# A change to a kernel

A Trainium2 kernel in raw Bass. Each change is traced through the code before it is run; then its result is given, and at the end why.

## The inputs

From the reference program:

~~~python
kernel_name = 'mk_perceiver_d1_seqx_r2_c8b27d'
~~~

The reference program's inputs, by name, type and shape:

~~~text
x: float32 [1, 512, 512]
ctx_1024: float32 [1, 8192, 512]
fside_BxSxS2_0: float32 [1, 512, 8192]
L0_xattn_Wq: float32 [512, 512]
L0_xattn_bq: float32 [512]
L0_xattn_Wk: float32 [512, 512]
L0_xattn_bk: float32 [512]
L0_xattn_Wv: float32 [512, 512]
L0_xattn_bv: float32 [512]
L0_xattn_beta_risk: float32 []
L0_xattn_beta_prio: float32 []
L0_xattn_beta_impl: float32 []
L0_attn_W_qkv: float32 [1536, 512]
L0_attn_b_qkv: float32 [1536]
L0_ffn_gate_w: float32 [8, 512]
L0_ffn_experts_gate_up: float32 [8, 1408, 512]
L0_ffn_experts_down: float32 [8, 512, 704]
L0_ffn_shared_gate_w: float32 [1408, 512]
L0_ffn_shared_up_w: float32 [1408, 512]
L0_ffn_shared_down_w: float32 [512, 1408]
L0_ffn_shared_expert_gate_w: float32 [1, 512]
~~~

## The kernel

This version passes the check below. Parts that the changes do not touch are left out, as marked.

~~~python
import itertools
from contextlib import ExitStack
import concourse.bass as bass
from concourse import mybir
F32 = mybir.dt.float32
F32R = mybir.dt.float32r
ALU = mybir.AluOpType
ACT = mybir.ActivationFunctionType
AX_X = mybir.AxisListType.X
P = 128
D = 512
S = 512
T = 8192
KC = D // P
ST = S // P
CT = T // P
U = 4
E = 8
NI = 704
SH = 11
CH = 3
WIDE = (256, 256, 192)
HALF = NI - 5 * P
MORE = 7
NU = E + MORE
RAW = 6
EPS = 1e-5
SCALE = float(D) ** -0.5
NEG = -1.0e30
HL = 3
LATE = 4 * KC
LATE_FROM = 16
EARLY = 48
GROUP = 4
# ... lines 35 to 41 stand in the diff
CREDIT = 3
def perceiver_layer(nc, x_in, stream1, ctx_in, wq_in, wk_in, wv_in, wqkv_in, gate_in, shared_in, up_in,
                    up_last_in, down_in,
                    cols_in, bv_in, bqkv_in, betas_in, out):
    with ExitStack() as scope:
        KB = 1024
        base = 16512
        def at(name, shape, dt, kb):
            return nc.alloc_sbuf_tensor_at(name, shape, dt, offset=base + int(kb * KB))
        def sem(name):
            return scope.enter_context(nc.semaphore(name))
        x = at("x", [P, ST, D], F32, 0)
        ident = at("ident", [P, P], F32, 8)
        ones = at("ones", [P, P], F32, 8.5)
        causal = at("causal", [P, P], F32, 9)
        lower = at("lower", [P, E * E], F32, 9.5)
        gate = at("gate", [P, KC, E + 1], F32, 9.75)
        cols = at("cols", [P, 20], F32, 10)
        stats = at("stats", [P, ST, 6], F32, 10.125)
        mv = at("mv", [P, ST, 2], F32, 10.25)
        std = at("std", [P, ST], F32, 10.3125)
        rstd = at("rstd", [P, ST], F32, 10.34375)
        beta = at("beta", [P, 1], F32, 10.375)
        mcol = at("mcol", [P, ST], F32, 10.40625)
        nbias = at("nbias", [P, ST], F32, 10.4375)
        rowsum = at("rowsum", [P, ST], F32, 10.46875)
        rinv = at("rinv", [P, ST], F32, 10.5)
        betas = at("betas", [P, 3], F32, 10.53125)
        lg = at("lg", [P, ST, E + 1], F32, 10.5625)
        ex = at("ex", [P, ST, E + 1], F32, 10.75)
        wn = at("wn", [P, ST, E], F32, 11)
        rank = at("rank", [P, ST, E], F32, 11.25)
        info_all = at("info_all", [P, NU, 2], F32, 11.5)
        row32 = at("row32", [P, 2, ST], F32, 11.75)
        row_of = at("row_of", [P, 2, ST], mybir.dt.int32, 11.78125)
        weight_of = at("weight_of", [P, 2, ST], F32, 11.8125)
        first_row = at("first_row", [P, E], F32, 11.84375)
        extra_row = at("extra_row", [P, E], F32, 11.875)
        kept32 = at("kept32", [P, 2, ST], F32, 11.90625)
        kept_of = at("kept_of", [P, 2, ST], mybir.dt.int32, 11.9375)
        gate_col = at("gate_col", [P, ST], F32, 10.90625)
# ... lines 83 to 88 left out
        ring1 = at("ring1", [P, U, 2, D], F32, 32)
        ring2 = at("ring2", [P, R2, 2, D], F32, 48)
        c_hi = at("c_hi", [P, 2, D], F32R, 68)
        c_lo = at("c_lo", [P, 2, D], F32R, 72)
        d_hi = [at(f"d_hi{s}", [P, 2, D], F32R, kb) for s, kb in enumerate((64, 12))]
        d_lo = [at(f"d_lo{s}", [P, 2, D], F32R, kb) for s, kb in enumerate((20, 24))]
        p32 = [at(f"p32{s}", [P, 2, S], F32, kb) for s, kb in enumerate((32, 40))]
        p_hi = [at(f"p_hi{s}", [P, 2, S], F32R, kb) for s, kb in enumerate((36, 44))]
        p_lo = [at(f"p_lo{s}", [P, 2, S], F32R, kb) for s, kb in enumerate((16, 68))]
        expsum = at("expsum", [P, 2, S], F32, 72)
        att = at("att", [P, CT, S], F32, 76)
        qb = at("qb", [P, S], F32, 204)
        factor = at("factor", [P, S], F32, 204)
        wq_hi = at("wq_hi", [P, KC, D], F32R, 76)
        wq_lo = at("wq_lo", [P, KC, D], F32R, 84)
        wk_hi = at("wk_hi", [P, KC, D], F32R, 92)
        wk_lo = at("wk_lo", [P, KC, D], F32R, 100)
        wq = at("wq", [P, KC, D], F32, 116)
        wk = at("wk", [P, KC, D], F32, 124)
        ln_a = at("ln_a", [P, ST, D], F32, 132)
        lna_hi = at("lna_hi", [P, KC, S], F32R, 140)
        lna_lo = at("lna_lo", [P, KC, S], F32R, 148)
        q_hi = at("q_hi", [P, KC, S], F32R, 164)
        q_lo = at("q_lo", [P, KC, S], F32R, 172)
        bv_b = at("bv_b", [P, D], F32, 194)
        diag_a = at("diag_a", [P, ST, P], F32, 64)
        late = at("late", [P, LATE, D], F32, 76)
        late_h = at("late_h", [P, LATE, D], F32R, 108)
        late_l = at("late_l", [P, LATE, D], F32R, 140)
        ln = at("ln", [P, ST, D], F32, 174)
        lnT_hi = at("lnT_hi", [P, KC, S], F32R, 182)
        lnT_lo = at("lnT_lo", [P, KC, S], F32R, 64)
        cT_hi = at("cT_hi", [P, KC, S], F32R, 190)
        cT_lo = at("cT_lo", [P, KC, S], F32R, 56)
        aq_hi = at("aq_hi", [P, KC, S], F32R, 12)
        aq_lo = at("aq_lo", [P, KC, S], F32R, 56)
        ak_hi = at("ak_hi", [P, KC, S], F32R, 20)
        ak_lo = at("ak_lo", [P, KC, S], F32R, 190)
        v32 = at("v32", [P, 2, D], F32, 28)
        v_hi = at("v_hi", [P, ST, D], F32R, 32)
        v_lo = at("v_lo", [P, ST, D], F32R, 48)
        probs = at("probs", [P, ST, S], F32, 40)
        pT_hi = at("pT_hi", [P, ST, S], F32R, 64)
        pT_lo = at("pT_lo", [P, ST, S], F32R, 56)
        bqkv_b = at("bqkv_b", [P, D], F32, 198)
        w_hi = [at(f"w_hi{s}", [P, 3, D], F32R, 12 + 12 * s) for s in range(HL)]
        w_lo = [at(f"w_lo{s}", [P, 3, D], F32R, 18 + 12 * s) for s in range(HL)]
        h_hi = at("h_hi", [P, 2, S], F32R, 48)
        h_lo = at("h_lo", [P, 2, S], F32R, 52)
        gated = at("gated", [P, 2, S], F32, 56)
        hid32 = at("hid32", [P, 2, S], F32, 60)
        raw = at("raw", [P, RAW, 3, D], F32, 72)
        raw_u = [at(f"raw_u{c}", [P, KC, 2 * WIDE[c]], F32, kb) for c, kb in enumerate((108, 116, 124))]
        raw_d = [at(f"raw_d{c}", [P, 2, D], F32, kb) for c, kb in enumerate((130, 134, 138))]
        wu_hi = [at(f"wu_hi{c}", [P, KC, 2 * WIDE[c]], F32R, kb) for c, kb in enumerate((142, 72, 90))]
        wu_lo = [at(f"wu_lo{c}", [P, KC, 2 * WIDE[c]], F32R, kb) for c, kb in enumerate((198, 80, 102))]
        wd_hi = [at(f"wd_hi{c}", [P, 2, D], F32R, kb) for c, kb in enumerate((96, 42, 16))]
        wd_lo = [at(f"wd_lo{c}", [P, 2, D], F32R, kb) for c, kb in enumerate((36, 12, 20))]
        rows_n = at("rows_n", [P, ST, D], F32, 152)
        y_hi = at("y_hi", [P, D], F32R, 168)
        y_lo = at("y_lo", [P, D], F32R, 170)
        xgn = at("xgn", [P, D], F32, 174)
        y_out = at("y_out", [P, D], F32, 172)
        met = at("met", [P, 2, ST, D], F32, 152)
        back = at("back", [P, S], F32R, 178)
        xg_hi = at("xg_hi", [P, KC, P], F32R, 180)
        xg_lo = at("xg_lo", [P, KC, P], F32R, 190)
        l_hi = at("l_hi", [P, KC, S], F32R, 182)
        l_lo = at("l_lo", [P, KC, S], F32R, 190)
        gated_e = at("gated_e", [P, CH, 2 * P], F32, 56)
        hid_e = at("hid_e", [P, CH, 2 * P], F32, 60)
        hh_e = at("hh_e", [P, CH, 2 * P], F32R, 48)
        hl_e = at("hl_e", [P, CH, 2 * P], F32R, 52)
        cmp_gt = at("cmp_gt", [P, ST, E * E], F32, 64)
        cmp_ge = at("cmp_ge", [P, ST, E * E], F32, 65)
        token_row = at("token_row", [P, S], F32, 66)
        slot_row = at("slot_row", [P, P], F32, 68)
        chosen = at("chosen", [P, 2, ST, E], F32, 68.5)
        carried = at("carried", [P, 2, ST, E], F32, 68.75)
        in_extra = at("in_extra", [P, ST, E], F32, 69)
        row_by = at("row_by", [P, ST, E], F32, 69.125)
        which_e = at("which_e", [P, MORE, E], F32, 69.25)
        hot = at("hot", [P, MORE, CH, E], F32, 69.5)
        token_col = at("token_col", [P, ST], F32, 71)
        counts = at("counts", [P, (ST + 1) * E], F32, 151)
        over = at("over", [P, CH, E], F32, 151.1875)
        extra_of = at("extra_of", [P, E], F32, 151.28125)
# ... lines 176 to 179 left out
        which = at("which", [P, MORE], mybir.dt.int32, 151.6875)
# ... lines 181 to 193 left out
        before = at("before", [P, P], mybir.dt.bfloat16, 204)
# ... lines 195 to 200 left out
        ps = scope.enter_context(nc.psum_tensor("ps", [P, 8, 512], F32))
# ... lines 202 to 229 left out
        qk2_lo_ready, v_hi_ready, v_lo_ready, pT_lo_ready = sem("qk2_lo_ready"), sem("v_hi_ready"), sem("v_lo_ready"), sem("pT_lo_ready")
        scale_ready, logitT_psum, lgT_ready = sem("scale_ready"), sem("logitT_psum"), sem("lgT_ready")
        sc_psum, nbias_ready, probs_ready, pT_psum, pT_ready, y_psum = sem("sc_psum"), sem("nbias_ready"), sem("probs_ready"), sem("pT_psum"), sem("pT_ready"), sem("y_psum")
# ... lines 233 to 351 left out
        def _(pool):
            steps = [0]
            def step(ins):
                steps[0] += 1
                ins.then_inc(pool_step, 1)
                pool.wait_ge(pool_step, steps[0])
            step(pool.memset(ident[:, :], 0.0))
            step(pool.affine_select(out=ident[:, :], in_=ident[:, :], compare_op=ALU.not_equal, fill=1.0,
                                    base=0, pattern=[[-1, P]], channel_multiplier=1))
            step(pool.memset(ones[:, :], 1.0))
            step(pool.memset(causal[:, :], 0.0))
            step(pool.affine_select(out=causal[:, :], in_=causal[:, :], compare_op=ALU.is_ge, fill=NEG,
# ... lines 364 to 447 left out
        def _(act):
# ... lines 449 to 454 left out
            def root(n, i, st):
                act.wait_ge(var_ready, (n - 1) * ST + i + 1)
                act.activation(std[:, st:st + 1], mv[:, st, 1:2], ACT.Sqrt).then_inc(std_ready, 1)
# ... lines 458 to 465 left out
            root(1, 0, 0)
            root(1, 1, 1)
            wq_high(0)
            evacuate_lnT(1, 0, 0, lna_hi, 4)
            root(1, 2, 2)
            wq_high(1)
            evacuate_lnT(1, 1, 1, lna_hi, 4)
            root(1, 3, 3)
# ... lines 474 to 490 left out
            for d in range(KC):
                act.wait_ge(qk_psum, d + 1)
                act.activation(qk_hi[:, d, :], ps[:, 4 + d, :], ACT.Copy, scale=SCALE).then_inc(qkhi_ready, 1)
# ... lines 494 to 561 left out
            def normal(n, i, st):
                act.wait_ge(scale_ready, (n - 2) * ST + i + 1)
                to = ln[:, st, :] if n == 2 else rows_n[:, st, 0:D]
                act.activation(to, x[:, st, :], ACT.Identity, scale=rstd[:, st:st + 1],
                               bias=nmr[:, st:st + 1]).then_inc(ln_ready, 1)
            for st in range(ST):
                root(2, st, st)
                if st >= 1:
                    evacuate_lnT(2, st - 1, st - 1, lnT_hi, 4)
                normal(2, st, st)
# ... lines 572 to 579 left out
            def exponentials(n, i):
                w = (i + 1) * P
                act.wait_ge(nbias_ready, n + 1)
                act.activation(probs[:, i, 0:w], ps[:, 4 + i, 0:w], ACT.Exp, bias=nbias[:, i:i + 1], scale=SCALE,
                               accum_out=rowsum[:, i:i + 1]).then_inc(probs_ready, 1)
            def evacuate_pT(n, i):
                w = (i + 1) * P
                act.wait_ge(pT_psum, n + 1)
                act.activation(pT_hi[:, i, 0:w], ps[:, i, 0:w], ACT.Copy).then_inc(pT_ready, 1)
            def shared_high(n):
                slot, w = n % RAW, n % HL
                act.wait_ge(down_done, n + (1 - HL + CREDIT))
                act.wait_ge(raw_full[slot], 16 * (n // RAW + 1))
                act.activation(w_hi[w][:, 0:2, :], raw[:, slot, 0:2, :], ACT.Copy).then_inc(whi_ready, 1)
                act.activation(w_hi[w][:, 2, :], raw[:, slot, 2, :], ACT.Copy).then_inc(down_hi_ready, 1)
# ... lines 595 to 611 left out
                act.wait_ge(y_psum_e, u * CH + CH)
                if not first:
                    act.wait_ge(y_stored, u * 16)
                act.activation(y_out[:, :], ps[:, 2, :], ACT.Copy).then_inc(y_ready, 1)
            def output_high(u, n):
                act.wait_ge(y_psum_e, u * CH + CH)
                act.wait_ge(info_read, n + 1)
                act.activation(y_hi[:, :], ps[:, 2, :], ACT.Copy, scale=info_s[:, 1:2]).then_inc(y_hi_ready, 1)
            def gathered_high(u, bank=6):
                act.wait_ge(turned_psum, u + 1)
                act.activation(xg_hi[:, :, :].rearrange("p k c -> p (k c)"), ps[:, bank, :],
                               ACT.Copy).then_inc(xg_hi_ready, 1)
            def unit(u, first=False, second=False, last=False):
                silu_e(u, 0)
                down_high(u, 1)
                if last:
                    output_high(u - 1, 0)
                elif not first:
                    keep(u - 1, first=second)
                if not last:
                    up_high(u + 1, 0)
                silu_e(u, 1)
                hidden_high(u, 0, last)
                if not first:
                    act.wait_ge(y_psum_e, u * CH)
                down_high(u, 2)
                silu_e(u, 2)
                hidden_high(u, 1, last)
                if not last:
                    gathered_high(u + 1)
                    up_high(u + 1, 1)
                    hidden_high(u, 2)
                    up_high(u + 1, 2)
                    act.wait_ge(y_psum_e, u * CH + 1)
                    down_high(u + 1, 0)
                else:
                    hidden_high(u, 2, last)
                    output_high(u, 1)
            for n, i in enumerate(DOWN):
                exponentials(n, i)
                if 1 <= n < ST - 1:
# ... lines 653 to 671 stand in the diff
            act.activation(lgT[0:E + 1, :], ps[0:E + 1, 4, :], ACT.Copy).then_inc(lgT_ready, 1)
            act.wait_ge(logit_ready, 1)
            act.activation(ex[:, :, 0:E], lg[:, :, 0:E], ACT.Exp).then_inc(gexp_ready, 1)
            act.activation(ex[:, :, E], lg[:, :, E], ACT.Exp, scale=-1.0).then_inc(gexp_ready, 1)
            for n in range(SH):
                silu(n)
                if n + 2 < SH:
                    shared_high(n + 2)
                if n == SH - 5:
                    up_high(0, 0)
                if n == SH - 3:
                    act.wait_ge(down_lo_ready, 8)
                    up_high(0, 1)
                if n == SH - 2:
                    act.wait_ge(down_lo_ready, 10)
                    up_high(0, 2)
            gathered_high(0, bank=1)
            act.wait_ge(down_lo_ready, 11)
            down_high(0, 0)
            act.wait_ge(down_done, 9 + CREDIT)
            unit(0, first=True)
            act.wait_ge(more_ready, 1)
            unit(1, second=True)
            final = act.value_load(more[0:1, 0:1], min_val=0, max_val=MORE) + (E - 1)
            with act.Fori(2, final) as e:
                unit(e)
            unit(final, last=True)
            act.wait_ge(met_rest, 16 * (ST - 2))
            for st in range(ST // 2, ST):
                act.activation(met[:, 1, st, :], met[:, 1, st, :], ACT.Copy, scale=weight_of[:, 1, st:st + 1]).then_inc(met_step, 1)
            act.wait_ge(added, 2 * ST + 2 + 2)
            act.dma_start(out[P:2 * P, :], x[:, 1, :]).then_inc(out_stored, 16)
            act.wait_ge(added, 2 * ST + 2 + 4)
            act.dma_start(out[3 * P:S, 0:D // 2], x[:, 3, 0:D // 2]).then_inc(out_stored, 16)
        @block.tensor
        def _(pe):
            pe.sem_inc(s_psum, 2)
            pe.sem_inc(pv_done, 2)
            pe.sem_inc(down_done, CREDIT)
            def turn_ln(n, i, st, src, bank):
                pe.wait_ge(ln_ready, (n - 1) * ST + i + 1)
                for k in range(KC):
                    mm = pe.transpose(ps[:, bank + st, k * P:(k + 1) * P], src[:, st, k * P:(k + 1) * P],
                                      ident[:, :])
# ... lines 716 to 731 left out
            def keep_warm(n, bank):
                for _ in range(n):
                    pe.matmul(ps[:, bank, 0:P], ones[:, :], ident[:, :], start=True, stop=True)
# ... lines 735 to 787 left out
            def turn_maximum(tiles, bank):
                pe.wait_ge(max_done, tiles + 1)
                for q in range(ST):
                    mm = pe.transpose(ps[:, bank, q * P:(q + 1) * P], runmax[:, q * P:(q + 1) * P], ident[:, :])
# ... lines 792 to 839 left out
            pe.wait_ge(summed, CT // 2 + 2)
            for st in range(ST):
                for t in range(2):
                    mm = pe.matmul(ps[:, 3, st:st + 1], expsum[:, t, st * P:(st + 1) * P], ones[:, 0:1],
                                   start=(t == 0), stop=(t == 1))
            mm.then_inc(sum_psum, 1)
            pe.wait_ge(late_lo, LATE)
            pe.wait_ge(cT_even, KC // 2)
            pe.wait_ge(cT_odd, KC // 2)
            def out_high(st):
                for k in range(KC):
                    a = cT_hi[:, k, st * P:(st + 1) * P]
                    pe.matmul(ps[:, st, :], a, late_h[:, 3 * KC + k, :], start=(k == 0), stop=False)
                    pe.matmul(ps[:, st, :], a, late_l[:, 3 * KC + k, :], start=False, stop=False)
            def out_low(st):
                pe.wait_ge(cT_lo_ready, KC)
                for k in range(KC):
                    mm = pe.matmul(ps[:, st, :], cT_lo[:, k, st * P:(st + 1) * P], late_h[:, 3 * KC + k, :],
                                   start=False, stop=(k == KC - 1))
                mm.then_inc(o_psum, 1)
            out_high(0)
            for st in range(ST):
                if st + 1 < ST:
                    if st + 1 == ST - 1:
                        pe.wait_ge(sum_read, 1)
                    out_high(st + 1)
                if st == ST - 2:
                    turn_ln(2, 0, 0, ln, 4)
                out_low(st)
            def value(st):
                pe.wait_ge(lnT_ready, ST + st + 1)
                pe.wait_ge(lnT_lo_ready, ST + st + 1)
                split_product(st, D, lambda k: both(lnT_hi, lnT_lo, k, st * P, (st + 1) * P),
                              lambda k: both(late_h, late_l, 3 * k + 2, 0, D), KC).then_inc(qkv_psum, 1)
            for st in range(1, ST):
                turn_ln(2, st, st, ln, 4)
                value(st - 1)
            value(ST - 1)
            for j in range(2 * KC):
                if j >= KC:
                    pe.wait_ge(v_ready, j - KC + 1)
# ... lines 881 to 886 stand in the diff
                    if n == 0:
                        pe.wait_ge(qk2_lo_ready, KC + k + 1)
                    pe.matmul(ps[:, 4 + i, 0:w], aq_hi[:, k, cut], ak_hi[:, k, 0:w], start=(k == 0), stop=False)
# ... lines 890 to 908 stand in the diff
            def side_high(n, part, bank, cols, opening):
                for k in range(KC):
                    for w in (w_hi, w_lo):
                        pe.matmul(ps[:, bank, cols], w[n][:, part, k * P:(k + 1) * P], l_hi[:, k, cols],
                                  start=(opening and k == 0 and w is w_hi), stop=False, skip_group_check=True)
            def side_begun(n, part, bank):
                pe.wait_ge(whi_ready, n + 1)
                pe.wait_ge(wlo_ready, n + 1)
                pe.wait_ge(lnT_ready, 2 * ST + 2)
                side_high(n, part, bank, first_half, True)
            def side_ended(n, part, bank, done):
                side_high(n, part, bank, second_half, False)
                for k in range(KC):
                    mm = pe.matmul(ps[:, bank, :], w_hi[n][:, part, k * P:(k + 1) * P], l_lo[:, k, :],
                                   start=False, stop=(k == KC - 1), skip_group_check=True)
                mm.then_inc(done, 1)
            keep_warm(WARM3[0], 0)
            turn_ln(3, 0, DOWN[0], rows_n, 4)
            keep_warm(WARM3[1], 0)
            turn_ln(3, 1, DOWN[1], rows_n, 4)
            keep_warm(WARM3[2], 0)
            side_begun(0, 0, 0)
            turn_ln(3, 2, DOWN[2], rows_n, 4)
            side_begun(0, 1, 2)
            turn_ln(3, 3, DOWN[3], rows_n, 4)
            side_begun(1, 0, 1)
            side_begun(1, 1, 3)
            pe.wait_ge(lnT_lo_ready, 3 * ST)
            logit_rows = ps[0:E + 1, 4, :]
            for k in range(KC):
                pe.matmul(logit_rows, gate_hi[:, k, :], l_hi[:, k, :], start=(k == 0), stop=False)
                pe.matmul(logit_rows, gate_hi[:, k, :], l_lo[:, k, :], start=False, stop=False)
                mm = pe.matmul(logit_rows, gate_lo[:, k, :], l_hi[:, k, :], start=False, stop=(k == KC - 1))
            mm.then_inc(logitT_psum, 1)
            def turn_logits():
                pe.wait_ge(lgT_ready, 1)
                for st in range(ST):
                    mm = pe.transpose(ps[:, 4, 16 * st:16 * st + E + 1], lgT[0:E + 1, st * P:(st + 1) * P],
                                      ident[0:E + 1, 0:E + 1])
                mm.then_inc(logit_psum, 1)
            def wait_split(n):
# ... lines 950 to 978 left out
            def turn_hidden(u, c, last=False):
                pe.wait_ge(prod_e_done, u * CH + (c + 1))
                for t in range(2):
                    mm = pe.transpose(turned_hidden(c, last)[:, t * P:(t + 1) * P], hid_e[:, c, t * P:(t + 1) * P],
                                      ident[:, :])
                mm.then_inc(hT_psum, 1)
            def down(u, c):
# ... lines 986 to 990 left out
                for t in range(2 if c < 2 else 1):
                    hi, lo = (h[:, c, t * P:(t + 1) * P] for h in (hh_e, hl_e))
                    for i, (a, b) in enumerate(((hi, wd_hi), (hi, wd_lo), (lo, wd_hi))):
# ... lines 994 to 998 left out
            def turn_gathered(u, bank=6):
                pe.wait_ge(xg_full, u * 16 + 16)
                for k in range(KC):
                    mm = pe.transpose(ps[:, bank, k * P:(k + 1) * P], xgn[:, k * P:(k + 1) * P], ident[:, :])
# ... lines 1003 to 1075 left out
        def _(dve):
            steps = [0]
            def step(ins):
                steps[0] += 1
                ins.then_inc(dve_step, 1)
                dve.wait_ge(dve_step, steps[0])
# ... lines 1082 to 1085 left out
            def normalize(n, i, st, to):
                dve.wait_ge(std_ready, (n - 1) * ST + i + 1)
                step(dve.reciprocal(rstd[:, st:st + 1], std[:, st:st + 1]))
                dve.tensor_scalar(to[:, st, :], x[:, st, :], mv[:, st, 0:1], rstd[:, st:st + 1],
                                  ALU.subtract, ALU.mult).then_inc(ln_ready, 1)
# ... lines 1091 to 1108 left out
            step(dve.tensor_tensor(mcol[:, :], cols[:, 0:4], cols[:, 4:8], ALU.mult))
            step(dve.tensor_reduce(nbias[:, 0:1], mcol[:, :], AX_X, ALU.add))
# ... lines 1111 to 1118 left out
            step(dve.tensor_scalar(qb[:, :], ps[:, 0, :], cols[:, 4:5], nbias[:, 0:1], ALU.mult, ALU.add))
            for e in range(1, KC):
                ins = dve.scalar_tensor_tensor(out=qb[:, :], in0=ps[:, e, :], scalar=cols[:, 4 + e:5 + e], in1=qb[:, :],
                                               op0=ALU.mult, op1=ALU.add)
# ... lines 1123 to 1125 left out
            for d in range(KC):
                dve.wait_ge(qkhi_ready, d + 1)
                dve.scalar_tensor_tensor(out=qk_lo[:, d, :], in0=ps[:, 4 + d, :], scalar=SCALE,
                                         in1=qk_hi[:, d, :].bitcast(F32), op0=ALU.mult,
# ... lines 1130 to 1135 left out
            def scored(g, s):
                dve.wait_ge(s_psum, g * U + (s + 1 + 2))
                dve.scalar_tensor_tensor(out=att[:, g * U + s, :], in0=ring1[:, s, 1, :], scalar=beta[:, 0:1],
                                         in1=ps[:, s, :], op0=ALU.mult, op1=ALU.add).then_inc(att_ready, 1)
# ... lines 1140 to 1143 left out
            def shift_columns(n, bank, diag):
                dve.wait_ge(maxT_psum, n)
                step(dve.tensor_reduce(mcol[:, :], ps[:, bank, :].rearrange("p (q c) -> p q c", q=ST), AX_X, ALU.max))
                if n == 1:
                    step(dve.tensor_scalar(nbias[:, :], ps[:, 6, 0:ST], SCALE, None, ALU.mult))
                step(dve.tensor_tensor(rowsum[:, :], mcol[:, :], nbias[:, :], ALU.add))
                step(dve.tensor_tensor(mcol[:, :], nbias[:, :], rowsum[:, :], ALU.subtract))
                dve.tensor_tensor(diag[:, :, :], ident[:, :].unsqueeze(1).to_broadcast([P, ST, P]),
                                  mcol[:, :].unsqueeze(2).to_broadcast([P, ST, P]), ALU.mult).then_inc(diag_ready, 1)
            def shift_pair(rows, by):
                dve.tensor_tensor(rows, rows, by[:, :].unsqueeze(1).to_broadcast([P, 2, S]),
                                  ALU.add).then_inc(shifted, 1)
            def early_shift(m):
                shift_pair(att[:, 2 * m:2 * m + 2, :], shift_a if m < GROUP else shift_b)
            def context_low(g, s):
                dve.wait_ge(hi2_ready, g * R2 + (s + 1))
                dve.tensor_tensor(d_lo[s % 2][:, :, :], ring2[:, s, :, :], d_hi[s % 2][:, :, :].bitcast(F32),
                                  ALU.subtract).then_inc(lo2_ready, 1)
            def probabilities_low(g, s):
                dve.wait_ge(p_hi_ready, g * R2 + (s + 1))
                dve.tensor_tensor(p_lo[s % 2][:, :, :], p32[s % 2][:, :, :], p_hi[s % 2][:, :, :].bitcast(F32),
                                  ALU.subtract).then_inc(p_lo_ready, 1)
            def total(g, s):
                dve.wait_ge(summed, g * R2 + (s + 2))
                dve.tensor_tensor(expsum[:, :, :], expsum[:, :, :], p32[s % 2][:, :, :], ALU.add).then_inc(summed, 1)
            def lows(g, s):
                context_low(g, s)
                probabilities_low(g, s)
                total(g, s)
            with dve.Fori(0, EARLY // U) as g:
                for s in range(U):
                    scored(g, s)
                    maximum(g, s)
            for t in range(EARLY, CT - 1):
                scored(t // U, t % U)
                if t == EARLY:
                    shift_columns(1, 4, diag_a)
                maximum(t // U, t % U)
                if t == EARLY + 5:
                    dve.wait_ge(shift_ready, 1)
                    early_shift(0)
                if t == EARLY + 7:
                    early_shift(1)
            dve.wait_ge(s_psum, CT + 2)
            context_low(0, 0)
            scored(CT // U - 1, U - 1)
            probabilities_low(0, 0)
            maximum(CT // U - 1, U - 1)
            dve.wait_ge(exp_done, 1)
# ... lines 1193 to 1200 stand in the diff
            dve.tensor_tensor(factor[:, :], shift_b[:, :], shift_a[:, :], ALU.subtract).then_inc(delta_ready, 1)
            lows(0, 3)
            early_shift(5)
            context_low(1, 0)
            probabilities_low(1, 0)
            dve.wait_ge(factor_ready, 1)
            for d in range(KC):
                if d < KC - 1:
                    dve.wait_ge(grouped, d + 1)
                else:
                    dve.wait_ge(pv_done, GROUP + 2)
                dve.tensor_tensor(ps[:, 4 + d, :], ps[:, 4 + d, :], factor[:, :], ALU.mult).then_inc(rescaled, 1)
            dve.wait_ge(summed, GROUP + 2)
            dve.tensor_tensor(expsum[:, :, :], expsum[:, :, :], factor[:, :].unsqueeze(1).to_broadcast([P, 2, S]),
                              ALU.mult).then_inc(resummed, 1)
            dve.wait_ge(resummed, 1)
            total(1, 0)
            early_shift(6)
            for s in range(1, R2):
                lows(1, s)
                early_shift(R2 + s + AHEAD)
            def late_low(g, s):
                c = g * R2 + (s - LATE_FROM)
                dve.wait_ge(late_hi, g * R2 + (s + 1 - LATE_FROM))
                dve.tensor_tensor(late_l[:, c, :], late[:, c, :], late_h[:, c, :].bitcast(F32),
                                  ALU.subtract).then_inc(late_lo, 1)
            with dve.Fori(2, LATE_FROM // R2) as g:
                for s in range(R2):
                    lows(g, s)
                    shift_pair(att[:, bass.ds((g * R2 + (s + AHEAD)) * 2, 2), :], shift_b)
            with dve.Fori(LATE_FROM // R2, CT // 2 // R2 - 1) as g:
                for s in range(R2):
                    lows(g, s)
                    shift_pair(att[:, bass.ds((g * R2 + (s + AHEAD)) * 2, 2), :], shift_b)
                    late_low(g, s)
            g = CT // 2 // R2 - 1
            for s in range(R2):
                lows(g, s)
                if s + AHEAD < R2:
                    m = g * R2 + s + AHEAD
# ... lines 1241 to 1252 left out
            dve.wait_ge(sum_read, 1)
            def scales(n, i, st):
                dve.wait_ge(std_ready, (n - 1) * ST + i + 1)
                step(dve.reciprocal(rstd[:, st:st + 1], std[:, st:st + 1]))
                dve.scalar_tensor_tensor(out=nmr[:, st:st + 1], in0=mv[:, st, 0:1], scalar=-1.0, in1=rstd[:, st:st + 1],
                                         op0=ALU.mult, op1=ALU.mult).then_inc(scale_ready, 1)
            def attended(st):
                dve.wait_ge(o_psum, st + 1)
                step(dve.scalar_tensor_tensor(out=x[:, st, :], in0=ps[:, st, :], scalar=rinv[:, st:st + 1],
                                              in1=x[:, st, :], op0=ALU.mult, op1=ALU.add))
                moments(st)
            for st in range(ST):
                attended(st)
                scales(2, st, st)
                if st >= 1:
                    low_lnT(2, st - 1, st - 1, lnT_hi, lnT_lo, 4)
            low_lnT(2, ST - 1, ST - 1, lnT_hi, lnT_lo, 4)
            dve.wait_ge(bqkv_loaded, 16)
            def value(st):
                dve.wait_ge(qkv_psum, st + 1)
                if st >= 2:
                    dve.wait_ge(v_hi_ready, st - 1)
                    dve.wait_ge(v_lo_ready, st - 1)
                dve.tensor_tensor(v32[:, st % 2, :], ps[:, st, :], bqkv_b[:, :], ALU.add).then_inc(v_ready, 1)
            def value_low(st):
                dve.wait_ge(v_ready, st + 1)
                dve.wait_ge(v_hi_ready, st + 1)
                dve.tensor_tensor(v_lo[:, st, :], v32[:, st % 2, :], v_hi[:, st, :].bitcast(F32),
                                  ALU.subtract).then_inc(v_lo_ready, 1)
            value(0)
            for st in range(1, ST):
                value(st)
                value_low(st - 1)
            value_low(ST - 1)
            step(dve.tensor_copy(gate_hi[:, :, :], gate[:, :, :]))
            dve.tensor_tensor(gate_lo[:, :, :], gate[:, :, :], gate_hi[:, :, :].bitcast(F32), ALU.subtract)
            dve.tensor_scalar(before[:, :], causal[:, :], -1.0, None, ALU.is_lt)
            step(dve.memset(ones16[:, :], 1.0))
            for j in range(2 * KC):
                dve.wait_ge(qk2_ready, j + 1)
                hi, lo = ((aq_hi, aq_lo) if j < KC else (ak_hi, ak_lo))
# ... lines 1294 to 1316 stand in the diff
                self_attended(n, DOWN[n])
                if n >= 1:
                    scales(3, n - 1, DOWN[n - 1])
                if n < 2:
                    turned_low(n + 2, DOWN[n + 2])
                moments(DOWN[n])
            scales(3, ST - 1, DOWN[ST - 1])
            for n in range(ST):
                low_lnT(3, n, DOWN[n], l_hi, l_lo, 4)
            dve.wait_ge(logit_psum, 1)
            step(dve.tensor_copy(lg[:, :, :], ps[:, 4, 0:16 * ST].rearrange("p (t c) -> p t c", c=16)[:, :, 0:E + 1]))
            le = lg[:, :, 0:E]
            step(dve.tensor_reduce(mcol[:, :], le, AX_X, ALU.max))
            step(dve.tensor_tensor(le, le, mcol[:, :].unsqueeze(2).to_broadcast([P, ST, E]), ALU.subtract))
            dve.sem_inc(logit_ready, 1)
            other = le.unsqueeze(2).to_broadcast([P, ST, E, E])
            own = le.unsqueeze(3).to_broadcast([P, ST, E, E])
            gt = cmp_gt[:, :, :].rearrange("p t (e j) -> p t e j", j=E)
            ge = cmp_ge[:, :, :].rearrange("p t (e j) -> p t e j", j=E)
            dve.tensor_tensor(gt, other, own, ALU.is_gt)
            step(dve.tensor_tensor(ge, other, own, ALU.is_ge))
            step(dve.tensor_tensor(cmp_ge[:, :, :], cmp_ge[:, :, :],
                                   lower[:, :].unsqueeze(1).to_broadcast([P, ST, E * E]), ALU.mult))
            step(dve.tensor_tensor(cmp_gt[:, :, :], cmp_gt[:, :, :], cmp_ge[:, :, :], ALU.max))
            step(dve.tensor_reduce(rank[:, :, :], gt, AX_X, ALU.add))
            dve.tensor_scalar(taken16[:, :, :], rank[:, :, :], 2.0, None, ALU.is_lt).then_inc(taken_ready, 1)
            def hidden(n):
                p = n % 2
                dve.wait_ge(silu_done, n + 1)
                dve.wait_ge(u_psum, n + 1)
                dve.wait_ge(down_done, n + (1 - 2 + CREDIT))
                h = hid32[:, p, :]
                dve.tensor_tensor(h, gated[:, p, :], ps[:, 2 + p, :], ALU.mult).then_inc(prod_done, 1)
                dve.wait_ge(prod_done, n + (1 + CREDIT))
                dve.tensor_copy(h_hi[:, p, :], h).then_inc(hhi_ready, 1)
                dve.wait_ge(hhi_ready, n + 1)
                dve.tensor_tensor(h_lo[:, p, :], h, h_hi[:, p, :].bitcast(F32), ALU.subtract).then_inc(h_ready, 1)
            def token_weights():
                dve.wait_ge(gexp_ready, 2)
                step(dve.tensor_scalar(ex[:, :, E], ex[:, :, E], 1.0, None, ALU.add))
                dve.reciprocal(gate_col[:, :], ex[:, :, E]).then_inc(gate_ready, 1)
                step(dve.tensor_reduce(rowsum[:, :], ex[:, :, 0:E], AX_X, ALU.add))
                step(dve.reciprocal(rinv[:, :], rowsum[:, :]))
                step(dve.tensor_tensor(wn[:, :, 0:E], ex[:, :, 0:E], rinv[:, :].unsqueeze(2).to_broadcast([P, ST, E]),
                                       ALU.mult))
            def extra_units():
# ... lines 1363 to 1366 left out
                step(dve.tensor_reduce(extra_of[:, :], over[:, :, :].rearrange("p b e -> p e b"), AX_X, ALU.add))
                step(dve.tensor_reduce(most[:, :], extra_of[:, :], AX_X, ALU.add))
                earlier = cmp_gt[:, 0, :].rearrange("p (e j) -> p e j", j=E)
                low = lower[:, :].rearrange("p (e j) -> p e j", j=E)
                step(dve.tensor_tensor(earlier, low, extra_of[:, :].unsqueeze(1).to_broadcast([P, E, E]), ALU.mult))
                step(dve.tensor_reduce(extra_from[:, :], earlier, AX_X, ALU.add))
            def further_units():
# ... lines 1374 to 1376 left out
                for m in range(MORE):
                    ins = dve.scalar_tensor_tensor(out=hot[:, m, :, :], in0=rank_of[:, :, :], scalar=float(m),
                                                   in1=over[:, :, :], op0=ALU.is_equal, op1=ALU.mult)
                step(ins)
                step(dve.tensor_reduce(hot_e[:, :, :], hot[:, :, :, :].rearrange("p m b e -> p m e b"), AX_X, ALU.add))
                step(dve.tensor_tensor(which_e[:, :, :], hot_e[:, :, :],
                                       slot_row[:, 0:E].unsqueeze(1).to_broadcast([P, MORE, E]), ALU.mult))
                step(dve.tensor_reduce(which32[:, :], which_e[:, :, :], AX_X, ALU.add))
                step(dve.tensor_copy(which[:, :], which32[:, :]))
                dve.tensor_scalar(no_more[:, :], most[:, :], 0.0, float(E - 1), ALU.is_equal, ALU.mult)
                step(dve.tensor_scalar(last_m[:, :], most[:, :], 1.0, None, ALU.subtract))
                step(dve.scalar_tensor_tensor(out=last_hot[:, :], in0=slot_row[:, 0:MORE], scalar=last_m[:, 0:1],
                                              in1=which32[:, :], op0=ALU.is_equal, op1=ALU.mult))
                step(dve.tensor_reduce(last32[:, :], last_hot[:, :], AX_X, ALU.add))
                step(dve.tensor_tensor(last_expert[:, :], last32[:, :], no_more[:, :], ALU.add))
                step(dve.tensor_scalar(limit[:, :], most[:, :], float(P), float(P * (E - 2)), ALU.mult, ALU.add))
                step(dve.tensor_scalar(kept32[:, :, :], row32[:, :, :], limit[:, 0:1], None, ALU.is_ge))
                step(dve.scalar_tensor_tensor(out=kept32[:, :, :], in0=row32[:, :, :], scalar=float(NU * P),
                                              in1=kept32[:, :, :], op0=ALU.subtract, op1=ALU.mult))
# ... lines 1396 to 1398 left out
            def slot_rows():
                in_unit = counts[:, 0:ST * E].rearrange("p (t e) -> p t e", e=E)
                dve.tensor_scalar(first_row[:, :], slot_row[:, 0:E], float(P), None, ALU.mult)
                dve.tensor_scalar(extra_row[:, :], extra_from[:, :], float(P), float(P * (E - 1)), ALU.mult, ALU.add)
# ... lines 1403 to 1405 left out
                step(dve.tensor_tensor(in_extra[:, :, :], in_extra[:, :, :],
                                       extra_row[:, :].unsqueeze(1).to_broadcast([P, ST, E]), ALU.mult))
                step(dve.tensor_tensor(row_by[:, :, :], row_by[:, :, :], in_extra[:, :, :], ALU.add))
                for c in range(2):
                    dve.scalar_tensor_tensor(out=carried[:, c, :, :], in0=rank[:, :, :], scalar=float(c),
                                             in1=wn[:, :, :], op0=ALU.is_equal, op1=ALU.mult)
                    ins = dve.scalar_tensor_tensor(out=chosen[:, c, :, :], in0=rank[:, :, :], scalar=float(c),
                                                   in1=row_by[:, :, :], op0=ALU.is_equal, op1=ALU.mult)
                step(ins)
                dve.tensor_reduce(weight_of[:, :, :], carried[:, :, :, :], AX_X, ALU.add)
                step(dve.tensor_reduce(row32[:, :, :], chosen[:, :, :, :], AX_X, ALU.add))
# ... lines 1417 to 1434 left out
            def product_e(u, c):
# ... lines 1436 to 1438 left out
                ins = dve.tensor_tensor(h, g_, u_, ALU.mult)
                if w < 2 * P:
                    ins = dve.tensor_tensor(hid_e[:, c, w:2 * P], g_[:, P:w], u_[:, P:w], ALU.mult)
# ... lines 1442 to 1456 left out
            def output_low(n):
                dve.wait_ge(y_hi_ready, n + 1)
                dve.scalar_tensor_tensor(out=y_lo[:, :], in0=ps[:, 2, :], scalar=info_s[:, 1:2], in1=y_hi[:, :].bitcast(F32),
                                         op0=ALU.mult, op1=ALU.subtract).then_inc(y_lo_ready, 1)
            def add_met(c, first, last):
# ... lines 1462 to 1466 left out
                for st in range(first, last):
                    dve.scalar_tensor_tensor(out=x[:, st, :], in0=met[:, c, st, :], scalar=weight_of[:, c, st:st + 1],
                                             in1=x[:, st, :], op0=ALU.mult, op1=ALU.add).then_inc(added, 1)
            def unit(u, first=False, next_to_last=False, last=False):
                if first:
# ... lines 1472 to 1474 left out
                    for st in range(ST):
                        dve.scalar_tensor_tensor(out=x[:, st, :], in0=ps[:, 4 + st, :], scalar=gate_col[:, st:st + 1],
                                                 in1=x[:, st, :], op0=ALU.mult, op1=ALU.add).then_inc(added, 1)
# ... lines 1478 to 1600 left out
~~~

## The check

Each version is built for the chip and then run in the instruction-level simulator with its race detector on. The run must end, and the outputs must be finite and agree with the reference within bounds. A version can fail by a data race, a semaphore race, a deadlock, NaN or inf, wrong values, a read of memory that it has not written, or a refusal by the build. The simulator fills memory that was never written with NaN and refuses most reads of bytes that still belong to an earlier tile.

## Change 1, to the kernel above

~~~diff
--- before.py
+++ after.py
@@ -35,7 +35,7 @@
 AHEAD = 2
 WARM = (6, 3, 4)
 WARM_END = 4
-WARM3 = (5, 8, 3)
+WARM3 = (5, 2, 5)
 R2 = 4
 DOWN = tuple(reversed(range(ST)))
 SB = 4
@@ -653,19 +653,20 @@
                     evacuate_pT(n - 1, DOWN[n - 1])
             act.wait_ge(sc_psum, ST)
             shared_high(0)
+            evacuate_pT(ST - 2, DOWN[ST - 2])
             act.activation(std[:, 0:1], ident[:, 0:1], ACT.Sqrt)
-            evacuate_pT(ST - 2, DOWN[ST - 2])
-            shared_high(1)
             evacuate_pT(ST - 1, DOWN[ST - 1])
             root(3, 0, DOWN[0])
+            shared_high(1)
+            root(3, 1, DOWN[1])
             for n in range(2):
-                root(3, n + 1, DOWN[n + 1])
                 normal(3, n, DOWN[n])
+            root(3, 2, DOWN[2])
             for n in range(2):
                 evacuate_lnT(3, n, DOWN[n], l_hi, 4)
+            normal(3, 2, DOWN[2])
             root(3, 3, DOWN[3])
-            for n in range(2, ST):
-                normal(3, n, DOWN[n])
+            normal(3, 3, DOWN[3])
             for n in range(2, ST):
                 evacuate_lnT(3, n, DOWN[n], l_hi, 4)
             act.wait_ge(logitT_psum, 1)
@@ -881,6 +882,11 @@
                 split_product((4 + j) % 8, S,
                               lambda k: both(late_h, late_l, 3 * k + j // KC, j % KC * P, (j % KC + 1) * P),
                               lambda k: both(lnT_hi, lnT_lo, k, 0, S), KC).then_inc(qkv_psum, 1)
+            def turn_probs(n, i):
+                pe.wait_ge(probs_ready, n + 1)
+                for k in range(i + 1):
+                    mm = pe.transpose(ps[:, i, k * P:(k + 1) * P], probs[:, i, k * P:(k + 1) * P], ident[:, :])
+                mm.then_inc(pT_psum, 1)
             for n, i in enumerate(DOWN):
                 w, cut = (i + 1) * P, slice(i * P, (i + 1) * P)
                 for k in range(KC):
@@ -890,19 +896,16 @@
                     pe.matmul(ps[:, 4 + i, 0:w], aq_hi[:, k, cut], ak_lo[:, k, 0:w], start=False, stop=False)
                     mm = pe.matmul(ps[:, 4 + i, 0:w], aq_lo[:, k, cut], ak_hi[:, k, 0:w], start=False, stop=(k == KC - 1))
                 mm.then_inc(sc_psum, 1)
-            def turn_probs(n, i):
-                pe.wait_ge(probs_ready, n + 1)
-                for k in range(i + 1):
-                    mm = pe.transpose(ps[:, i, k * P:(k + 1) * P], probs[:, i, k * P:(k + 1) * P], ident[:, :])
-                mm.then_inc(pT_psum, 1)
+                if n == ST - 2:
+                    turn_probs(0, DOWN[0])
             def attend(n, i):
                 pe.wait_ge(pT_lo_ready, n + 1)
                 pe.wait_ge(v_lo_ready, ST)
                 split_product(4 + i, D, lambda k: (pT_hi[:, i, k * P:(k + 1) * P], pT_lo[:, i, k * P:(k + 1) * P]),
                               lambda k: (v_hi[:, k, :], v_lo[:, k, :]), i + 1).then_inc(y_psum, 1)
             for n, i in enumerate(DOWN):
-                turn_probs(n, i)
                 if n >= 1:
+                    turn_probs(n, i)
                     attend(n - 1, DOWN[n - 1])
             attend(ST - 1, DOWN[ST - 1])
             first_half, second_half = slice(S // 2, S), slice(0, S // 2)
@@ -1193,8 +1196,8 @@
             dve.tensor_copy(expsum[:, :, :], p32[0][:, :, :]).then_inc(summed, 1)
             early_shift(2)
             lows(0, 1)
+            early_shift(3)
             shift_columns(2, 0, diag_b)
-            early_shift(3)
             lows(0, 2)
             dve.wait_ge(shift_ready, 2)
             early_shift(4)
@@ -1294,23 +1297,24 @@
                 dve.scalar_tensor_tensor(out=lo[:, j % KC, :], in0=ps[:, (4 + j) % 8, :], scalar=cols[:, 8 + j:9 + j],
                                          in1=hi[:, j % KC, :].bitcast(F32), op0=ALU.add,
                                          op1=ALU.subtract).then_inc(qk2_lo_ready, 1)
-            for n, i in enumerate(DOWN):
-                w = (i + 1) * P
-                dve.wait_ge(sc_psum, n + 1)
-                step(dve.tensor_tensor(ps[:, 4 + i, i * P:w], ps[:, 4 + i, i * P:w], causal[:, :], ALU.add))
-                step(dve.tensor_reduce(mcol[:, i:i + 1], ps[:, 4 + i, 0:w], AX_X, ALU.max))
-                dve.tensor_scalar(nbias[:, i:i + 1], mcol[:, i:i + 1], -SCALE, None, ALU.mult).then_inc(nbias_ready, 1)
             def turned_low(n, i):
                 w = (i + 1) * P
                 dve.wait_ge(pT_ready, n + 1)
                 dve.tensor_tensor(pT_lo[:, i, 0:w], ps[:, i, 0:w], pT_hi[:, i, 0:w].bitcast(F32),
                                   ALU.subtract).then_inc(pT_lo_ready, 1)
+            for n, i in enumerate(DOWN):
+                w = (i + 1) * P
+                if n == ST - 1:
+                    turned_low(0, DOWN[0])
+                dve.wait_ge(sc_psum, n + 1)
+                step(dve.tensor_tensor(ps[:, 4 + i, i * P:w], ps[:, 4 + i, i * P:w], causal[:, :], ALU.add))
+                step(dve.tensor_reduce(mcol[:, i:i + 1], ps[:, 4 + i, 0:w], AX_X, ALU.max))
+                dve.tensor_scalar(nbias[:, i:i + 1], mcol[:, i:i + 1], -SCALE, None, ALU.mult).then_inc(nbias_ready, 1)
             def self_attended(n, i):
                 dve.wait_ge(y_psum, n + 1)
                 step(dve.scalar_tensor_tensor(out=x[:, i, :], in0=ps[:, 4 + i, :], scalar=rinv[:, i:i + 1],
                                               in1=x[:, i, :], op0=ALU.mult, op1=ALU.add))
-            for n in range(2):
-                turned_low(n, DOWN[n])
+            turned_low(1, DOWN[1])
             dve.wait_ge(probs_ready, ST)
             step(dve.reciprocal(rinv[:, :], rowsum[:, :]))
             for n in range(ST):
~~~

### Trace

1. The diff, hunk by hunk.
 - `WARM3` changes from (5, 8, 3) to (5, 2, 5): counts of throwaway matmuls into bank 0.
 - ACT: `evacuate_pT(2)` goes ahead of the dummy `Sqrt`. `shared_high(1)` goes behind `root(3, 0)`. The roots, normals and lnT evacuations of n = 0..3 are interleaved anew.
 - PE: `turn_probs` is defined earlier. `turn_probs(0, DOWN[0])` is issued after score n = 2 and before score n = 3.
 - PE: the later loop calls `turn_probs` only for n >= 1.
 - DVE: `early_shift(3)` goes before `shift_columns(2, 0, diag_b)`.
 - DVE: `turned_low(0, DOWN[0])` goes inside the mask and maximum loop, at n = 3, before its `sc_psum` wait. `turned_low(1)` stays behind the loop.

2. `WARM3`. `keep_warm` writes ps bank 0, columns 0:128. It follows `attend(3)`, which waits for `pT_lo_ready` 4. That wait comes after DVE's read of bank 0 in `turned_low(3, 0)`, and that read itself waits for ACT's evacuation. The next use, `side_begun(0, 0, 0)`, is on PE and opens with start=True. Only the length of the warm-up changes.

3. Do the ACT and DVE orders of the third norm block each other?
 - DVE n = 0: y_psum 1, then `turned_low(2)` needs pT_ready 3. ACT evacuates n = 2 before any root.
 - DVE n = 1: `scales(3, 0)` needs std_ready 9. `root(3, 0)` needs only `moments(DOWN[0])`, already issued. `turned_low(3)` needs pT_ready 4, and ACT evacuates that before root 0.
 - `shared_high(1)` waits for down_done 1 + (1 - 3 + 3) = 2, and PE preloads 3. Its raw load is a DMA whose issue is not printed.
 - DVE n = 2: `scales(3, 1)` needs std_ready 10, given by `root(3, 1)`, which needs moments n = 1.
 - ACT `normal(3, 0)` and `normal(3, 1)` need scale_ready 5 and 6. `root(3, 2)` needs moments n = 2, which DVE issues after scales 1.
 - DVE n = 3: `scales(3, 2)` needs std_ready 11, from `root(3, 2)`, which waits for nothing later on DVE.
 - ACT's lnT evacuations 0 and 1 need PE's turns 0 and 1, which need ln_ready 9 and 10. PE then stops in `side_begun` at lnT_ready 2*4+2 = 10, reached by those evacuations. `normal(3, 2)` follows and frees PE's turn 2.
 The chain runs to its end.

4. The dummy `Sqrt` writes std[:, 0:1]. Column 0 is DOWN[3], rewritten by `root(3, 3)` on ACT and read only after std_ready 12. Column 0's earlier reader, `scales(2, 0, 0)`, is long past. Its data use is unchanged by the move.

5. Does the early `turn_probs(0)` deadlock?
 - PE after score 2 waits for probs_ready 1, from ACT's `exponentials(0)`, which needs nbias_ready 1, which needs sc_psum 1. All are available.
 - ACT: exp 0, exp 1 (nbias 2), evacuate_pT(0) (pT_psum 1), exp 2 (nbias 3), evacuate_pT(1) (pT_psum 2, from PE after score 3 and probs_ready 2), exp 3 (nbias 4).
 - DVE: nbias 1, 2, 3, then `turned_low(0)` waits for pT_ready 1, then sc_psum 4 and nbias 4. None needs exp 3.
 No cycle exists.

6. Is bank 3 free when `turn_probs(0, 3)` writes it? Its former content is product j = 7, bank (4+7) % 8 = 3. Score n = 0 waits for `qk2_lo_ready` KC+k+1 = 8 at k = 3. The DVE low part of j = 7 reads bank 3 after ACT's high part, by `dve.wait_ge(qk2_ready, j + 1)`. Scores use banks 7, 6, 5, 4. Bank 3 is free.

7. Which SBUF bytes do the moved writes reach?
 - `evacuate_pT(0, 3)` writes pT_hi[:, 3, 0:512]. pT_hi is at 64 KB, so this is 70 to 72 KB. The scores read aq_hi (12 to 20), ak_hi (20 to 28), ak_lo (190 to 198) and aq_lo (56 to 64). There is no overlap, and the former lnT_lo at 64 was last read by the j products before the scores.
 - `turned_low(0, 3)` has w = 512 and writes pT_lo[:, 3, 0:512]. pT_lo is `at("pT_lo", [P, ST, S], F32R, 56)`: a row is 2 KB, so row 3 is 62 to 64 KB.
 - `aq_lo = at("aq_lo", [P, KC, S], F32R, 56)`: slice k = 3 is also 62 to 64 KB, the same bytes.

8. Is aq_lo dead by then? Score n = 3 has i = 0, w = 128, cut = 0:128 and reads `aq_lo[:, k, cut]` as its stationary operand for k = 0..3. At k = 3 that is bytes 62 to 62.5 KB, exactly the first 128 columns of pT_lo[:, 3]. Score 3 stands behind `turn_probs(0)` on PE.

9. Which waits precede DVE's write?
 - Its own loop has met sc_psum 1, 2 and 3. The sc_psum 4 wait is the line after `turned_low(0, DOWN[0])`.
 - Inside, `dve.wait_ge(pT_ready, n + 1)` asks for 1. That comes from ACT's evacuation 0, behind pT_psum 1, raised by the last transpose of `turn_probs(0)`. That transpose precedes score 3 in PE's queue, so its completion says nothing of score 3.
 - ACT before that evacuation waited for nbias_ready 1 and 2 only, which lead back to sc_psum 2.
 No path leads from score 3's read to the write. Previously both `turned_low` calls stood behind the whole loop, hence behind sc_psum 4, which covered every aq_lo read.

10. Could PE's speed close it? PE has 12 narrow matmuls after the turn while ACT evacuates 512 columns and DVE then starts. The read may often finish first, so the numbers might even come out right. But that is timing, not a semaphore. The engines are separate instruction streams ordered only through semaphores, as the Trainium skill's page "Trainium Architecture — The Big Picture" says, and unsynchronised access to one memory is a hazard there.

11. Remaining places.
 - `turned_low(1, 2)` runs behind the loop, so behind sc_psum 4.
 - `early_shift(3)` is m = 3 < GROUP, so it uses shift_a, already gated by shift_ready 1. It touches att[6:8], and the count of `shifted` keeps its order. `shift_columns(2)` touches mcol, rowsum and diag_b, disjoint from att. Nothing there waits for the moved increment backwards.
 - `shared_high(0)` writes w_hi[0] at 12 to 18 KB over aq_hi, after `act.wait_ge(sc_psum, ST)`. `shared_high(1)` is later still.

12. Weighing: steps 2 to 6 and 11 give no failure, and the semaphore chains complete. Steps 7 to 9 give one fault present on every schedule: DVE's write of pT_lo[:, 3, 0:128] and PE's read of aq_lo[:, 3, 0:128] share bytes with no ordering. The race detector should report this write against the read. Wrong values would be only a possible consequence. The forecast is a data race.

Verdict before the run: it fails with a data race (chance of passing: 4 in 100).

### Result

The version failed with a data race.

~~~text
RaceCondition: Single-core race (core 0)
WRITE(pT_lo_133) without proper synchronization with prior op READ(aq_lo_125) which is PE instruction #1959, but this WRITE is only synchronized with PE instructions through #1947.
Prior Instruction I-3466 :  PE Matmult out=[dt.float32@ps_set+2048:[[4096, 128], [1, 128]]] in=[dt.float32r@ak_hi_126_set+1536:[[2048, 128], [1, 128]], dt.float32r@aq_lo_125_set+1536:[[2048, 128], [1, 128]]] start_tensor_calc=False stop_tensor_calc=True tile_size=(128, 128) tile_position=(0, 0)  update:S[sc_psum]++1
Current Instruction I-5137 : DVE TensorTensor wait:S[pT_ready]>=1 out=[dt.float32r@pT_lo_133_set+1536:[[2048, 128], [1, 512]]] in=[dt.float32@ps_set+1536:[[4096, 128], [1, 512]], dt.float32@pT_hi_132_set+1536:[[2048, 128], [1, 512]]] op=AluOpType.subtract  update:S[pT_lo_ready]++1
~~~

## Trying a fix

Steps 7 to 9 found this: #1959 is score 3's last matmul, reading `aq_lo` row 3 (+1536); the DVE write knows only #1947, twelve matmuls earlier, the last transpose of `turn_probs(0)`. The early `turned_low(0, DOWN[0])` needs `sc_psum` 4 first; placing it behind that existing wait keeps it early.

~~~diff
--- before.py
+++ after.py
@@ -1305,7 +1305,7 @@
             for n, i in enumerate(DOWN):
                 w = (i + 1) * P
+                dve.wait_ge(sc_psum, n + 1)
                 if n == ST - 1:
                     turned_low(0, DOWN[0])
-                dve.wait_ge(sc_psum, n + 1)
                 step(dve.tensor_tensor(ps[:, 4 + i, i * P:w], ps[:, 4 + i, i * P:w], causal[:, :], ALU.add))
                 step(dve.tensor_reduce(mcol[:, i:i + 1], ps[:, 4 + i, 0:w], AX_X, ALU.max))
~~~

The wait for `sc_psum` 4 covers all of score 3's reads of `aq_lo`, so the write of `pT_lo` follows them. PE raises that count without needing DVE's low part, and `pT_ready` 1 needs only `nbias_ready` 2, so no cycle arises. All counts and allocations stay the same. The remaining risk is a second fault in the other reordered lines, some resting on left-out code, such as the raw loads and low halves around `shared_high(1)`. Chance of passing: 93 in 100.

The patched version passed the check.

The pass confirms that the wait for `sc_psum` 4 closes the reported race and that no second fault shows in the check; the patched version was not run on a chip. The patch cures the fault. It gives up the overlap of this `turned_low` with score 3, but keeps the early turn. The forecast's "needs only `nbias_ready` 2" is false: the evacuation also has `act.wait_ge(pT_psum, n + 1)`. PE raises that count behind score 2 and ahead of score 3, so there is still no cycle. The raw loads and the low halves stand in left-out lines, so for them the pass is the only evidence here.

## Why change 1 failed

Engines are ordered only by semaphores, as the Trainium skill's overview says. A wait on a count that PE raised before score 3 cannot order a write after score 3's read. A chip would be exposed too, since an early write corrupts the last score; whether it lands early is timing, not run.

The trace in hindsight. The forecast of a data race was right, and by the true cause. Steps 7 to 9 decided it, and they hold. Step 11 rested partly on unprinted lines: the places of `diag_b` and `shift_a` and the `shifted` waits, where "disjoint from att" could not be read off. Step 3 left the raw load open. The patched version keeps these reorderings, so the simulator's pass closes those doubts for the check, not for the chip.

To carry over. When a write is moved ahead of a semaphore wait, list every buffer placed at the same bytes and find the last read and the last write of those bytes on each engine, the writing one included. Then check that a wait or an explicit drain still ahead of the moved write follows each of them, directly or through a chain of other waits; between two PE matmuls program order can serve. A count raised by an instruction that stands earlier in that engine's queue does not cover a later access.
